# A change to a kernel

A Trainium2 kernel in Tile for eight cores. Each change is traced through the code before it is run; then its result is given, and at the end why.

## The inputs

From the reference program:

~~~python
kernel_name = 'mk_macaron_d1_jaxref_r8_404431'
~~~

The reference program's inputs, by name, type and shape, before any split over the cores:

~~~text
L0_attn_x: bfloat16 [1, 1024, 256]
L0_attn_W_c: bfloat16 [256, 64]
L0_attn_W_cp: bfloat16 [256, 192]
L0_attn_W_qc: bfloat16 [192, 2048]
L0_attn_W_qr: bfloat16 [192, 1024]
L0_attn_W_kc: bfloat16 [64, 2048]
L0_attn_W_kr: bfloat16 [256, 64]
L0_attn_W_v: bfloat16 [64, 2048]
L0_attn_W_o: bfloat16 [2048, 256]
L0_attn_W_idx: bfloat16 [256, 1024]
L0_attn_W_gate: bfloat16 [256, 8]
L0_attn_W_sq: bfloat16 [128, 128]
L0_attn_W_sk: bfloat16 [128, 128]
L0_attn_W_sv: bfloat16 [128, 128]
L0_attn_W_iout: bfloat16 [128, 256]
L0_ffn_gate_w: bfloat16 [8, 256]
L0_ffn_expert_w: bfloat16 [8, 256, 256]
L0_ffn_expert_b: bfloat16 [8, 256]
~~~

## The kernel

This version passes the check below.

~~~python
import numpy as np
import ml_dtypes
import concourse.bass as bass
from concourse import mybir
G = [list(range(8))]
F32, BF, FH = mybir.dt.float32, mybir.dt.bfloat16, mybir.dt.float16
A = mybir.AluOpType
AF = mybir.ActivationFunctionType
AX = mybir.AxisListType
SCALE = 1.0 / np.sqrt(192.0)
NEG = -1.0e30
def input_shard_spec():
    cols = (None, ("core_a", "core_b", "hbm"))
    return {
        "L0_attn_W_qc": cols,
        "L0_attn_W_qr": cols,
        "L0_attn_W_kc": cols,
        "L0_attn_W_v": cols,
        "L0_attn_W_o": (("core_a", "core_b", "hbm"), None),
        "L0_attn_W_idx": cols,
    }
def _as32(a):
    return np.ascontiguousarray(a).view(np.float32)
def _tables():
    inv = 1.0 / 10000.0 ** (np.arange(0, 64, 2).astype(np.float32) / 64)
    fr = np.outer(np.arange(1024, dtype=np.float32), inv)
    cos, sin = np.cos(fr).astype(np.float32), np.sin(fr).astype(np.float32)
    cc = np.concatenate([cos, cos], 1)
    ss = np.concatenate([-sin, sin], 1)
    tab = np.zeros((8, 128, 264), np.float32)
    sel = np.zeros((8, 8, 128), np.float32)
    for r in range(8):
        t = 8 * np.arange(128) + r
        kt = np.zeros((128, 256), np.float16)
        kt[64:, 0:128] = cc[t].T * SCALE
        kt[64:, 128:256] = ss[t].T * SCALE
        tab[r, :, 0:128] = _as32(kt)
        tab[r, :, 128:192] = _as32(np.concatenate([cc[t], ss[t]], 1).astype(np.float16))
        q = 8 * (np.arange(128) % 16) + r
        key = 8 * (np.arange(128) % 16) + np.arange(128) // 16
        mask = np.where(key[None, :] > q[:, None], NEG, 0.0).astype(ml_dtypes.bfloat16)
        tab[r, :, 192:256] = _as32(mask)
        tab[r, :, 256:264] = 128 * np.arange(8)[None, :] + np.arange(128)[:, None]
        sel[r, r, :] = 1.0
    st = np.zeros((128, 128), np.float32)
    st[:, 0:64] = _as32(np.eye(128).astype(ml_dtypes.bfloat16))
    st[:, 64:128] = _as32(np.eye(128).astype(np.float16))
    return tab, sel, st
def kernel(tc, ins, outs):
    nc = tc.nc
    x = ins["L0_attn_x"]
    out = outs[0]
    tab_np, sel_np, st_np = _tables()
    tab_d = nc.inline_tensor(tab_np, name="tabs")
    st_d = nc.inline_tensor(st_np, name="statics")
    sel_d = nc.inline_tensor(sel_np, name="sels")
    with (
        tc.sbuf_pool(name="sb", bufs=1) as sb,
        tc.sbuf_pool(name="wk", bufs=3) as wk,
        tc.psum_pool(name="ps", bufs=2) as ps,
        tc.manual_schedule(),
    ):
        def psS():
            return ps.tile([128, 1024], F32, name="psS", tag="S", bufs=2)
        def psT(dt=FH):
            return ps.tile([128, 512 if dt == F32 else 1024], dt, name="psT", tag="T", bufs=2)
        def psO(dt=F32):
            return ps.tile([128, 512 if dt == F32 else 1024], dt, name="psO", tag="O", bufs=1)
        def psX(dt=F32):
            return ps.tile([128, 512 if dt == F32 else 1024], dt, name="psX", tag="X", bufs=1)
        nc.scalar.preload_act_table_set("natural_log_exp_and_others")
        we = sb.tile([128, 16, 256], BF, name="we")
        wev = ins["L0_ffn_expert_w"].rearrange("e (h o) d -> o (e h) d", h=2)
        def load_we(eng, j):
            eng.dma_start(out=we[:, 4 * j:4 * j + 4, :], in_=wev[:, 4 * j:4 * j + 4, :])
        xb = sb.tile([128, 256], BF, name="xb")
        xv = x[0].rearrange("(k r) d -> k r d", r=8)
        eb = sb.tile([8, 256], BF, name="eb")
        gw = sb.tile([8, 256], BF, name="gw")
        st = sb.tile([128, 128], F32, name="st")
        load_we(nc.sync, 0)
        nc.scalar.dma_start(out=st[:], in_=st_d[:, :])
        load_we(nc.scalar, 1)
        nc.scalar.dma_start(out=gw[:], in_=ins["L0_ffn_gate_w"][:, :])
        nc.scalar.dma_start(out=eb[:], in_=ins["L0_ffn_expert_b"][:, :])
        pid = nc.sync.partition_id()
        mine = bass.ds(pid, 1)
        nc.sync.dma_start(out=xb[:], in_=xv[:, mine, :].rearrange("k a d -> k (a d)"))
        load_we(nc.sync, 2)
        load_we(nc.sync, 3)
        wqc = sb.tile([96, 2, 2, 128], BF, name="wqc")
        nc.scalar.dma_start(out=wqc[:], in_=ins["L0_attn_W_qc"].rearrange("(c p) (g n) -> p c g n", p=96, g=2))
        wkv = sb.tile([64, 2, 2, 128], BF, name="wkv")
        for j, n in enumerate(("L0_attn_W_kc", "L0_attn_W_v")):
            nc.sync.dma_start(out=wkv[:, j], in_=ins[n].rearrange("p (g n) -> p g n", g=2))
        wqr = sb.tile([96, 2, 2, 64], BF, name="wqr")
        nc.sync.dma_start(out=wqr[:], in_=ins["L0_attn_W_qr"].rearrange("(c p) (g n) -> p c g n", p=96, g=2))
        wo = sb.tile([128, 2, 256], BF, name="wo")
        nc.sync.dma_start(out=wo[:], in_=ins["L0_attn_W_o"].rearrange("(g p) n -> p g n", p=128))
        tab = sb.tile([128, 264], F32, name="tab")
        nc.sync.dma_start(out=tab[:], in_=tab_d[mine].rearrange("a p c -> (a p) c"))
        selm = sb.tile([8, 128], F32, name="selm")
        nc.sync.dma_start(out=selm[:], in_=sel_d[mine].rearrange("a p c -> (a p) c"))
        wz = sb.tile([128, 512], BF, name="wz")
        nc.vector.memset(wz[:], 0.0)
        idb = st[:, 0:64].bitcast(BF)
        idh = st[:, 64:128].bitcast(FH)
        idf = sb.tile([128, 128], F32, name="idf")
        nc.gpsimd.tensor_copy(idf[:], idb)
        wk_in = sb.tile([128, 2, 128], BF, name="wk_in")
        nc.gpsimd.dma_start(out=wk_in[:, :, 0:64], in_=ins["L0_attn_W_c"].rearrange("(c p) n -> p c n", p=128))
        nc.gpsimd.dma_start(out=wk_in[:, :, 64:128], in_=ins["L0_attn_W_kr"].rearrange("(c p) n -> p c n", p=128))
        wcp = sb.tile([128, 2, 192], BF, name="wcp")
        nc.gpsimd.dma_start(out=wcp[:], in_=ins["L0_attn_W_cp"].rearrange("(c p) n -> p c n", p=128))
        wgt = sb.tile([128, 2, 8], BF, name="wgt")
        nc.gpsimd.dma_start(out=wgt[:], in_=ins["L0_attn_W_gate"].rearrange("(c p) n -> p c n", p=128))
        wio = sb.tile([128, 128], BF, name="wio")
        widx = sb.tile([128, 2, 128], BF, name="widx")
        wsss = sb.tile([128, 3, 128], BF, name="wsss")
        def late_loads():
            nc.gpsimd.dma_start(out=wio[:], in_=ins["L0_attn_W_iout"][:, 0:128])
            nc.gpsimd.dma_start(out=widx[:], in_=ins["L0_attn_W_idx"].rearrange("(c p) n -> p c n", p=128))
            for j, n in enumerate(("L0_attn_W_sq", "L0_attn_W_sk", "L0_attn_W_sv")):
                nc.gpsimd.dma_start(out=wsss[:, j, :], in_=ins[n][:, :])
        late_loads()
        tokid = tab[:, 256:264]
        ktab = tab[64:128, 0:128].bitcast(FH)
        qtab = tab[:, 128:192].bitcast(FH)
        qcos, qsin = qtab[:, 0:64], qtab[:, 64:128]
        maskb = tab[:, 192:256].bitcast(BF)
        ones128 = sb.tile([128, 128], BF, name="ones128")
        nc.vector.memset(ones128[:], 1.0)
        onesh = sb.tile([8, 128], FH, name="onesh")
        nc.vector.memset(onesh[:], 1.0)
        epst = sb.tile([128, 1], F32, name="epst")
        nc.vector.memset(epst[:], 1e-5)
        V = sb.tile([128, 8, 65], FH, name="V")
        pw = psO()
        def fill(k, n=512):
            for _ in range(k):
                nc.tensor.matmul(pw[:, 0:n], lhsT=wz[:, 0:128], rhs=wz[:, 0:n], start=True, stop=True)
        fill(5)
        fill(1, 256)
        def ln_stats(src, n):
            stats = sb.tile([128, 6], F32, name=f"stats{n}")
            nc.vector.bn_stats(out=stats[:], in_=src)
            mv = sb.tile([128, 2], F32, name=f"mv{n}")
            nc.vector.bn_aggr(out=mv[:], in_=stats[:])
            rstd = sb.tile([128, 1], F32, name=f"rstd{n}")
            nc.scalar.activation(out=rstd[:], in_=mv[:, 1:2], func=AF.Ln, bias=epst[:])
            nc.scalar.activation(out=rstd[:], in_=rstd[:], func=AF.Exp, scale=-0.5)
            return mv, rstd
        def ln_apply(dst, src, mv, rstd):
            nc.vector.tensor_scalar(out=dst, in0=src, scalar1=mv[:, 0:1], scalar2=rstd[:],
                                    op0=A.subtract, op1=A.mult)
        def tr2(src, n, dt=FH):
            p = psT(dt)
            for c in range(2):
                nc.tensor.transpose(p[:, c * 128:(c + 1) * 128], src[:, c * 128:(c + 1) * 128],
                                    idh if dt == FH else idb)
            t = sb.tile([128, 2, 128], dt, name=f"tr{n}")
            nc.vector.tensor_copy(t[:].rearrange("p c t -> p (c t)"), p[:, 0:256])
            return t
        def gating(L, r, n):
            m8 = sb.tile([128, 8], F32, name=f"m8{n}")
            nc.vector.max(out=m8[:], in_=L)
            nm = sb.tile([128, 1], F32, name=f"nm{n}")
            nc.vector.tensor_scalar(out=nm[:], in0=m8[:, 0:1], scalar1=r, scalar2=-1.0, op0=A.mult, op1=A.mult)
            E = sb.tile([128, 8], F32, name=f"E{n}")
            nc.scalar.activation(out=E[:], in_=L, func=AF.Exp, bias=nm[:], scale=r)
            def rest():
                wm = sb.tile([128, 8], F32, name=f"wm{n}")
                den = sb.tile([128, 1], F32, name=f"den{n}")
                nc.vector.scalar_tensor_tensor(out=wm[:], in0=L, scalar=m8[:, 1:2], in1=E[:],
                                               op0=A.is_ge, op1=A.mult, accum_out=den[:])
                nc.vector.reciprocal(out=den[:], in_=den[:])
                w = sb.tile([128, 8], F32, name=f"w{n}")
                nc.vector.tensor_scalar(out=w[:], in0=wm[:], scalar1=den[:], scalar2=0.5, op0=A.mult, op1=A.mult)
                return w
            return rest
        class Moe:
            def __init__(self, n):
                self.n = n
                self.ys = [psS(), None]
                self.t = sb.tile([128, 8, 256], FH, name=f"moet{n}")
                self.acc = psO()
            def src(self, e):
                if self.ys[(e % 4) // 2] is None:
                    self.ys[1] = psS()
                o = 512 * (e % 2) + 256 * (e // 4)
                return self.ys[(e % 4) // 2][:, o:o + 256]
            def dense(self, es, xT):
                for e in es:
                    for c in range(2):
                        nc.tensor.matmul(self.src(e), lhsT=xT[:, c, :], rhs=weT[:, c, 256 * e:256 * e + 256],
                                         start=(c == 0), stop=(c == 1))
            def wh(self, w):
                self.whs = sb.tile([128, 8], FH, name=f"wh{self.n}")
                nc.vector.tensor_copy(self.whs[:], w[:])
            def whT(self):
                p = psX(FH)
                nc.tensor.transpose(p[0:8, 0:128], self.whs[:], idh)
                self.whTs = sb.tile([8, 128], FH, name=f"whT{self.n}")
                nc.vector.tensor_copy(self.whTs[:], p[0:8, 0:128])
            def bias(self, start):
                nc.tensor.matmul(self.acc[:, 0:256], lhsT=self.whTs[:], rhs=eb[:], start=start, stop=False)
            def evac(self, es, w):
                for e in es:
                    if e % 2 == 0:
                        nc.vector.tensor_scalar(out=self.t[:, e, :], in0=self.src(e), scalar1=w[:, e:e + 1],
                                                scalar2=None, op0=A.mult)
                    else:
                        nc.scalar.activation(out=self.t[:, e, :], in_=self.src(e), func=AF.Copy, scale=w[:, e:e + 1])
            def sum(self, es):
                for e in es:
                    nc.tensor.matmul(self.acc[:, 0:256], lhsT=idh, rhs=self.t[:, e, :], start=False, stop=(e == 7))
        weT = sb.tile([128, 2, 2048], BF, name="weT")
        def tr_we(j, ps2):
            for c in range(2):
                for b in range(4):
                    nc.tensor.transpose(ps2[c][:, b * 128:(b + 1) * 128], we[:, 4 * j + b, c * 128:(c + 1) * 128], idb)
        def cp_we(j, c, ps2):
            if c == 0:
                nc.vector.tensor_copy(weT[:, 0, j * 512:(j + 1) * 512], ps2[0][:, 0:512])
            else:
                nc.scalar.copy(out=weT[:, 1, j * 512:(j + 1) * 512], in_=ps2[1][:, 0:512])
        t0 = (psT(BF), psT(BF))
        tr_we(0, t0)
        cp_we(0, 0, t0)
        cp_we(0, 1, t0)
        gwp = psX(BF)
        for c in range(2):
            nc.tensor.transpose(gwp[:, c * 8:(c + 1) * 8], gw[:, c * 128:(c + 1) * 128], idb[0:8, 0:8])
        gwT = sb.tile([128, 2, 8], BF, name="gwT")
        nc.vector.tensor_copy(gwT[:].rearrange("p c t -> p (c t)"), gwp[:, 0:16])
        mv1, r1 = ln_stats(xb[:], "1")
        xT0 = sb.tile([128, 2, 128], BF, name="xT0")
        px = psO(BF)
        for c in range(2):
            nc.tensor.transpose(px[:, c * 128:(c + 1) * 128], xb[:, c * 128:(c + 1) * 128], idb)
        nc.vector.tensor_copy(xT0[:].rearrange("p c t -> p (c t)"), px[:, 0:256])
        lg = psX()
        for c in range(2):
            nc.tensor.matmul(lg[:, 0:8], lhsT=ones128[:], rhs=gwT[:, c, :], start=(c == 0), stop=(c == 1))
        scr = ps.tile([128, 2, 1024], BF, name="scr", tag="S", bufs=2)
        t1 = (scr[:, 0], scr[:, 1])
        tr_we(1, t1)
        for c in range(2):
            nc.tensor.matmul(lg[:, 8:16], lhsT=xT0[:, c, :], rhs=gwT[:, c, :], start=(c == 0), stop=(c == 1))
        lgs = sb.tile([128, 8], F32, name="lgs")
        nc.vector.tensor_copy(lgs[:], lg[:, 0:8])
        nmu = sb.tile([128, 1], F32, name="nmu")
        nc.vector.tensor_scalar(out=nmu[:], in0=mv1[:, 0:1], scalar1=-1.0, scalar2=None, op0=A.mult)
        L1 = sb.tile([128, 8], F32, name="L1")
        nc.vector.scalar_tensor_tensor(out=L1[:], in0=lgs[:], scalar=nmu[:], in1=lg[:, 8:16],
                                       op0=A.mult, op1=A.add)
        xh1 = sb.tile([128, 256], FH, name="xh1")
        ln_apply(xh1[:], xb[:], mv1, r1)
        cp_we(1, 1, t1)
        px = psO(FH)
        for c in range(2):
            nc.tensor.transpose(px[:, c * 128:(c + 1) * 128], xh1[:, c * 128:(c + 1) * 128], idh)
        gate1 = gating(L1[:], r1[:], "1")
        xT1 = sb.tile([128, 2, 128], FH, name="xT1")
        nc.vector.tensor_copy(xT1[:].rearrange("p c t -> p (c t)"), px[:, 0:256])
        cp_we(1, 0, t1)
        t2 = (psT(BF), psT(BF))
        tr_we(2, t2)
        m1 = Moe("1")
        m1.dense((0, 1), xT1)
        cp_we(2, 0, t2)
        cp_we(2, 1, t2)
        w1 = gate1()
        t3 = (psT(BF), psT(BF))
        tr_we(3, t3)
        m1.dense((2, 3), xT1)
        cp_we(3, 0, t3)
        cp_we(3, 1, t3)
        m1.evac((0, 1, 2, 3), w1)
        m1.wh(w1)
        QWm = sb.tile([96, 2, 2, 128], FH, name="QWm")
        for c in range(2):
            nc.gpsimd.tensor_copy(
                QWm[:, c, :, 64:128].rearrange("p h (two j) -> p h two j", two=2),
                wqr[:, c].rearrange("p h (j two) -> p h two j", two=2))
        p = psT(BF)
        for g in range(2):
            for c in range(2):
                nc.tensor.transpose(p[:, (g * 2 + c) * 96:(g * 2 + c + 1) * 96], wqc[:, c, g, :], idb[0:96, 0:96])
        for g in range(2):
            for j in range(2):
                nc.tensor.transpose(p[:, 384 + (g * 2 + j) * 64:384 + (g * 2 + j + 1) * 64], wkv[:, j, g, :],
                                    idb[0:64, 0:64])
        wT = sb.tile([128, 768], BF, name="wT")
        nc.vector.tensor_copy(wT[:, 0:640], p[:, 0:640])
        m1.dense((4, 5), xT1)
        nc.tensor.matmul(m1.acc[:, 0:256], lhsT=idb, rhs=xb[:], start=True, stop=False)
        m1.whT()
        m1.dense((6, 7), xT1)
        m1.sum((0, 1, 2, 3))
        m1.bias(False)
        pa = psX()
        for g in range(2):
            for c in range(2):
                nc.tensor.matmul(pa[0:96, (c * 2 + g) * 64:(c * 2 + g + 1) * 64],
                                 lhsT=wT[:, (g * 2 + c) * 96:(g * 2 + c + 1) * 96],
                                 rhs=wT[:, 384 + g * 128:384 + g * 128 + 64], start=True, stop=True)
        m1.evac((4, 5, 6, 7), w1)
        nc.scalar.copy(out=QWm[:, :, :, 0:64], in_=pa[0:96, 0:256].rearrange("p (c h n) -> p c h n", c=2, h=2))
        m1.sum((4, 5, 6, 7))
        x1p = m1.acc[:, 0:256]
        wkx = sb.tile([128, 2, 192], BF, name="wkx")
        nc.gpsimd.tensor_copy(wkx[:, :, 0:64], wk_in[:, :, 0:64])
        wkr = wk_in[:, :, 64:128].rearrange("p c (j two) -> p c two j", two=2)
        nc.gpsimd.tensor_copy(wkx[:, :, 64:128].rearrange("p c (two j) -> p c two j", two=2), wkr)
        for u in range(2):
            nc.gpsimd.tensor_copy(wkx[:, :, 128 + 32 * u:160 + 32 * u], wkr[:, :, 1 - u, :])
        wg32 = sb.tile([128, 2, 8], F32, name="wg32")
        nc.gpsimd.tensor_copy(wg32[:], wgt[:])
        nc.gpsimd.memset(V[:, :, 64:65], 1.0)
        QW = sb.tile([96, 8, 512], FH, name="QW")
        with tc.collective(replica_groups=G, shared_outs=[QW[:]], sems=1, stream="w") as cc:
            (recv,) = cc.sems
            inc = cc.remote_dma_broadcast_einops(QW[:], QWm[:].rearrange("p c h n -> p (c h n)"),
                                                 remote_sem=recv, repeat="R p f -> S p R f")
            cc.wait_inc(recv, inc, acquire=[QW[:]])
        mv2, r2 = ln_stats(x1p, "2")
        xh2 = sb.tile([128, 256], FH, name="xh2")
        ln_apply(xh2[:], x1p, mv2, r2)
        xT2 = tr2(xh2, "x2")
        x1 = sb.tile([128, 256], F32, name="x1")
        nc.scalar.copy(out=x1[:], in_=x1p)
        pk = psX()
        pkr = psT(F32)
        for c in range(2):
            nc.tensor.matmul(pkr[64:128, 0:128], lhsT=wkx[:, c, 64:128], rhs=xT2[:, c, :], start=(c == 0), stop=(c == 1))
        for c in range(2):
            nc.tensor.matmul(pkr[64:128, 128:256], lhsT=wkx[:, c, 128:192], rhs=xT2[:, c, :],
                             start=(c == 0), stop=(c == 1))
        for c in range(2):
            nc.tensor.matmul(pk[0:64, 0:128], lhsT=wkx[:, c, 0:64], rhs=xT2[:, c, :], start=(c == 0), stop=(c == 1))
        pc = psT(F32)
        cpT = sb.tile([96, 2, 128], FH, name="cpT")
        for m in range(2):
            for c in range(2):
                nc.tensor.matmul(pc[0:96, m * 128:(m + 1) * 128], lhsT=wcp[:, c, m * 96:(m + 1) * 96],
                                 rhs=xT2[:, c, :], start=(c == 0), stop=(c == 1))
        kT = sb.tile([128, 128], FH, name="kT")
        kt1 = sb.tile([128, 2, 128], F32, name="kt1")
        nc.scalar.activation(out=kT[0:64, :], in_=pk[0:64, 0:128], func=AF.Copy, scale=float(SCALE))
        nc.vector.tensor_tensor(out=kt1[64:128].rearrange("p a t -> p (a t)"), in0=pkr[64:128, 0:256], in1=ktab,
                                op=A.mult)
        nc.vector.tensor_tensor(out=kT[64:128, :], in0=kt1[64:128, 0, :], in1=kt1[64:128, 1, :], op=A.add)
        nc.scalar.copy(out=cpT[:].rearrange("p c t -> p (c t)"), in_=pc[0:96, 0:256])
        KA = sb.tile([128, 8, 128], FH, name="KA")
        with tc.collective(replica_groups=G, shared_outs=[KA[:]], sems=1, stream="k") as cc:
            (recv,) = cc.sems
            inc = cc.remote_dma_broadcast_einops(KA[:], kT[:], remote_sem=recv, repeat="R p f -> S p R f")
            cc.wait_inc(recv, inc, acquire=[KA[:]])
        xh32 = sb.tile([128, 256], F32, name="xh32")
        ln_apply(xh32[:], x1[:], mv2, r2)
        p = psX(F32)
        for c in range(2):
            nc.tensor.transpose(p[:, c * 128:(c + 1) * 128], xh32[:, c * 128:(c + 1) * 128], idf[:])
        xT32 = sb.tile([128, 2, 128], F32, name="xT32")
        nc.scalar.copy(out=xT32[:].rearrange("p c t -> p (c t)"), in_=p[:, 0:256])
        pg = psX()
        for c in range(2):
            nc.tensor.matmul(pg[0:8, 0:128], lhsT=wg32[:, c, :], rhs=xT32[:, c, :], start=(c == 0), stop=(c == 1))
        gT = sb.tile([8, 128], F32, name="gT")
        nc.scalar.copy(out=gT[:], in_=pg[0:8, 0:128])
        GA = sb.tile([8, 8, 128], F32, name="GA")
        XA = sb.tile([128, 8, 256], FH, name="XA")
        with tc.collective(replica_groups=G, shared_outs=[GA[:], XA[:]], sems=1, stream="x") as cc:
            (recv,) = cc.sems
            inc = cc.remote_dma_broadcast_einops(GA[:], gT[:], remote_sem=recv, repeat="R p f -> S p R f")
            inc += cc.remote_dma_broadcast_einops(XA[:], xh2[:], remote_sem=recv, repeat="R p f -> S p R f")
            cc.wait_inc(recv, inc, acquire=[GA[:], XA[:]])
        qT = sb.tile([128, 2, 8, 8, 16], FH, name="qT")
        QWv = QW[:].rearrange("p R (c g f) -> p c g R f", c=2, g=2)
        PQ = {}
        def q_mm(g):
            PQ[g] = pq = psS()
            for s in range(2):
                for c in range(2):
                    nc.tensor.matmul(pq[:, s * 512:(s + 1) * 512], lhsT=cpT[:, c, :], rhs=QWv[:, c, g, 4 * s:4 * s + 4, :],
                                     start=(c == 0), stop=(c == 1))
        def q_half(g, s):
            qtok = wk.tile([128, 4, 128], FH, name="qtok")
            nc.scalar.copy(out=qtok[:].rearrange("p h n -> p (h n)"), in_=PQ[g][:, s * 512:(s + 1) * 512])
            qv = qtok[:, :, 64:128]
            t1 = wk.tile([128, 4, 64], FH, name="qt1")
            t2 = wk.tile([128, 4, 64], FH, name="qt2")
            nc.vector.tensor_tensor(out=t1[:], in0=qv, in1=qcos.unsqueeze(1).to_broadcast([128, 4, 64]), op=A.mult)
            for u in range(2):
                nc.vector.tensor_tensor(
                    out=t2[:, :, 32 * u:32 * u + 32], in0=qv[:, :, 32 * (1 - u):32 * (1 - u) + 32],
                    in1=qsin[:, 32 * u:32 * u + 32].unsqueeze(1).to_broadcast([128, 4, 32]), op=A.mult)
            nc.vector.tensor_tensor(out=qv, in0=t1[:], in1=t2[:], op=A.add)
            pt = psT()
            for h in range(4):
                nc.tensor.transpose(pt[:, h * 128:(h + 1) * 128], qtok[:, h, :], idh)
            src = pt[:, 0:512].rearrange("p (h i q) -> p h i q", h=4, i=8)
            dst = qT[:, g, :, 4 * s:4 * s + 4, :].rearrange("p i h q -> p h i q")
            if s == 0:
                nc.vector.tensor_copy(dst, src)
            else:
                nc.scalar.copy(out=dst, in_=src)
        KR = sb.tile([64, 8, 8, 16], FH, name="KR")
        nc.gpsimd.tensor_copy(KR[:], KA[0:64].rearrange("p R (i k) -> p i R k", k=16))
        x1h = sb.tile([128, 2, 256], BF, name="x1h")
        nc.gpsimd.tensor_copy(x1h[:, 0, :], x1[:])
        nc.gpsimd.tensor_tensor(out=x1h[:, 1, :], in0=x1[:], in1=x1h[:, 0, :], op=A.subtract)
        def values():
            pv = psX(FH)
            for i in range(8):
                nc.tensor.transpose(pv[:, i * 64:(i + 1) * 64], KR[:, i].rearrange("p R k -> p (R k)"), idh[0:64, 0:64])
            nc.vector.tensor_copy(V[:, :, 0:64], pv[:, 0:512].rearrange("p (i d) -> p i d", i=8))
        Mm = sb.tile([128, 256], FH, name="Mm")
        Nr = sb.tile([128, 256], FH, name="Nr")
        MA = sb.tile([128, 8, 256], FH, name="MA")
        def out_weights():
            p = psX(BF)
            nc.tensor.transpose(p[:, 0:128], wio[:], idb)
            nc.scalar.copy(out=wT[:, 640:768], in_=p[:, 0:128])
            pm = psX()
            for g in range(2):
                nc.tensor.matmul(pm[64 * g:64 * g + 64, 0:256], lhsT=wT[:, 384 + g * 128 + 64:384 + g * 128 + 128],
                                 rhs=wo[:, g, :], start=True, stop=True)
            for g in range(2):
                nc.tensor.matmul(pm[:, 256:512], lhsT=wT[:, 640:768], rhs=wo[:, g, :], start=(g == 0), stop=(g == 1))
            nc.scalar.activation(out=Mm[:], in_=pm[:, 0:256], func=AF.Copy, scale=float(1.0 / SCALE))
            nc.scalar.copy(out=Nr[:], in_=pm[:, 256:512])
            with tc.collective(replica_groups=G, shared_outs=[MA[:]], sems=1, stream="m") as cc:
                (recv,) = cc.sems
                inc = cc.remote_dma_broadcast_einops(MA[:], Mm[:], remote_sem=recv, repeat="R p f -> S p R f")
                cc.wait_inc(recv, inc, acquire=[MA[:]])
        flat = GA[:].rearrange("p R k -> p (R k)")
        C = {}
        def idx0():
            C["t8"] = t8 = sb.tile([8, 8], F32, name="t8")
            nc.vector.max(out=t8[:], in_=flat)
        def idx1():
            ti = sb.tile([8, 8], mybir.dt.uint32, name="ti")
            nc.vector.max_index(out=ti[:], in_max=C["t8"][:], in_values=flat)
            tf = sb.tile([8, 8], F32, name="tf")
            nc.vector.tensor_copy(tf[:], ti[:])
            C["pi"] = pi = psX()
            nc.tensor.matmul(pi[:, 0:8], lhsT=selm[:], rhs=tf[:], start=True, stop=True)
        def idx2():
            tib = sb.tile([128, 8], F32, name="tib")
            nc.vector.tensor_copy(tib[:], C["pi"][:, 0:8])
            oh = sb.tile([128, 8, 8], FH, name="oh")
            nc.vector.tensor_tensor(out=oh[:], in0=tokid.unsqueeze(2).to_broadcast([128, 8, 8]),
                                    in1=tib[:].unsqueeze(1).to_broadcast([128, 8, 8]), op=A.is_equal)
            C["px"] = px = psX()
            for c in range(2):
                for R in range(8):
                    nc.tensor.matmul(px[:, c * 8:c * 8 + 8], lhsT=XA[:, R, c * 128:(c + 1) * 128], rhs=oh[:, R, :],
                                     start=(R == 0), stop=(R == 7))
        def idx3():
            xsT = sb.tile([128, 2, 8], FH, name="xsT")
            nc.vector.tensor_copy(xsT[:].rearrange("p c k -> p (c k)"), C["px"][:, 0:16])
            C["p2"] = p2 = psX()
            for c in range(2):
                nc.tensor.matmul(p2[:, 0:8], lhsT=widx[:, c, :], rhs=xsT[:, c, :], start=(c == 0), stop=(c == 1))
        def idx4():
            selT = sb.tile([128, 8], FH, name="selT")
            nc.vector.tensor_copy(selT[:], C["p2"][:, 0:8])
            C["p3"] = p3 = psX()
            for j in range(2):
                nc.tensor.matmul(p3[:, 8 * j:8 * j + 8], lhsT=wsss[:, j, :], rhs=selT[:], start=True, stop=True)
            nc.tensor.matmul(p3[0:8, 128:256], lhsT=selT[:], rhs=wsss[:, 2, :], start=True, stop=True)
        def idx5():
            sqk = sb.tile([128, 16], FH, name="sqk")
            nc.vector.tensor_copy(sqk[:], C["p3"][:, 0:16])
            C["sv"] = sv = sb.tile([8, 128], FH, name="sv")
            nc.vector.tensor_copy(sv[:], C["p3"][0:8, 128:256])
            C["p4"] = p4 = psX()
            nc.tensor.matmul(p4[0:8, 0:8], lhsT=sqk[:, 0:8], rhs=sqk[:, 8:16], start=True, stop=True)
        def idx6():
            isd = float(1.0 / np.sqrt(128.0))
            smx = sb.tile([8, 1], F32, name="smx")
            nc.vector.tensor_reduce(out=smx[:], in_=C["p4"][0:8, 0:8], axis=AX.X, op=A.max, negate=True)
            nc.vector.tensor_scalar(out=smx[:], in0=smx[:], scalar1=isd, scalar2=None, op0=A.mult)
            C["sP"] = sP = sb.tile([8, 8], FH, name="sP")
            C["sl"] = sl = sb.tile([8, 1], F32, name="sl")
            nc.scalar.activation(out=sP[:], in_=C["p4"][0:8, 0:8], func=AF.Exp, bias=smx[:], scale=isd,
                                 accum_out=sl[:])
        def idx7():
            sl = C["sl"]
            nc.vector.reciprocal(out=sl[:], in_=sl[:])
            slb = sb.tile([8, 1], FH, name="slb")
            nc.vector.tensor_scalar(out=slb[:], in0=sl[:], scalar1=0.125, scalar2=None, op0=A.mult)
            C["p5"] = p5 = psX()
            nc.tensor.matmul(p5[0:8, 0:1], lhsT=C["sP"][:], rhs=slb[:], start=True, stop=True)
        def idx8():
            su = sb.tile([8, 1], FH, name="su")
            nc.vector.tensor_copy(su[:], C["p5"][0:8, 0:1])
            C["p6"] = p6 = psX()
            nc.tensor.matmul(p6[:, 0:1], lhsT=C["sv"][:], rhs=su[:], start=True, stop=True)
        def idx9():
            sbT = sb.tile([128, 1], FH, name="sbT")
            nc.vector.tensor_copy(sbT[:], C["p6"][:, 0:1])
            C["p7"] = p7 = psX()
            nc.tensor.matmul(p7[0:1, 0:256], lhsT=sbT[:], rhs=Nr[:], start=True, stop=True)
        CA = sb.tile([8, 256], FH, name="CA")
        def idx10():
            cR = sb.tile([1, 256], FH, name="cR")
            nc.vector.tensor_copy(cR[:], C["p7"][0:1, 0:256])
            with tc.collective(replica_groups=G, shared_outs=[CA[:]], sems=1, stream="c") as cc:
                (recv,) = cc.sems
                inc = cc.remote_dma_broadcast_einops(CA[:], cR[:], remote_sem=recv, repeat="R p f -> S (R p) f")
                cc.wait_inc(recv, inc, acquire=[CA[:]])
        idx_steps = [idx0, idx1, idx2, idx3, idx4, idx5, idx6, idx7, idx8, idx9, idx10]
        KAv = KA[:].rearrange("p R (i k) -> p i R k", k=16)
        OT = sb.tile([128, 8, 8, 16], FH, name="OT")
        PO = psO()
        units = [(7, (0,)), (6, (0,)), (7, (1,)), (6, (1,)), (5, (0,)), (5, (1,)), (4, (0,)), (4, (1,)),
                 (3, (0, 1)), (2, (0, 1)), (1, (0, 1)), (0, (0, 1))]
        S, P, NM, PTP, PTS = {}, {}, {}, {}, {}
        def st_qk(u):
            i, gs = units[u]
            S[u] = s = psS()
            nb = (i + 4) // 4
            for g in gs:
                o = 512 * g if len(gs) == 2 else 0
                lq = qT[:, g, i].rearrange("p h q -> p (h q)")
                for b in range(nb):
                    hi = min(4 * b + 4, i + 1)
                    nc.tensor.matmul(s[:, o + 512 * b:o + 128 * hi], lhsT=lq, rhs=KAv[:, 4 * b:hi],
                                     start=True, stop=(b != nb - 1))
                nc.tensor.matmul(s[:, o + 128 * i:o + 128 * i + 128], lhsT=idb, rhs=maskb, start=False, stop=True)
        def st_max(u):
            i, gs = units[u]
            nk = 128 * (i + 1)
            NM[u] = nm = wk.tile([128, 2], F32, name="nmx")
            if len(gs) == 2:
                nc.vector.tensor_reduce(out=nm[:], in_=S[u][:].rearrange("p (g k) -> p g k", g=2)[:, :, 0:nk],
                                        axis=AX.X, op=A.max, negate=True)
            else:
                nc.vector.tensor_reduce(out=nm[:, 0:1], in_=S[u][:, 0:nk], axis=AX.X, op=A.max, negate=True)
        def st_exp(u):
            i, gs = units[u]
            nk = 128 * (i + 1)
            P[u] = pp = wk.tile([128, 1024], FH, name="P")
            for n, g in enumerate(gs):
                o = 512 * n
                nc.scalar.activation(out=pp[:, o:o + nk], in_=S[u][:, o:o + nk], func=AF.Exp, bias=NM[u][:, n:n + 1])
        def st_tr(u):
            i, gs = units[u]
            nk = 128 * (i + 1)
            PTP[u] = pt = psT()
            for n in range(len(gs)):
                for j in range(i + 1):
                    nc.tensor.transpose(pt[:, n * nk + j * 128:n * nk + (j + 1) * 128],
                                        P[u][:, 512 * n + j * 128:512 * n + (j + 1) * 128], idh)
        def st_pt(u):
            i, gs = units[u]
            w = 128 * (i + 1) * len(gs)
            PTS[u] = PT = wk.tile([128, 1024], FH, name="PT")
            if u in (9, 11):
                nc.vector.tensor_copy(PT[:, 0:w], PTP[u][:, 0:w])
            else:
                nc.scalar.copy(out=PT[:, 0:w], in_=PTP[u][:, 0:w])
        def st_pv(u):
            i, gs = units[u]
            nk = 128 * (i + 1)
            po = PO[:, 256 * (i % 2):256 * (i % 2) + 256]
            for n, g in enumerate(gs):
                for j in range(i + 1):
                    nc.tensor.matmul(po[:, 128 * g:128 * g + 65], lhsT=PTS[u][:, n * nk + j * 128:n * nk + (j + 1) * 128],
                                     rhs=V[:, j, :], start=(j == 0), stop=(j == i))
        OS = {}
        def norm(u):
            i, gs = units[u]
            if gs[-1] == 0:
                return
            pov = PO[:, 256 * (i % 2):256 * (i % 2) + 256].rearrange("p (g d) -> p g d", g=2)
            rl = wk.tile([128, 2], F32, name="rl")
            nc.vector.reciprocal(out=rl[:], in_=pov[:, :, 64])
            OS[u] = osb = wk.tile([128, 2, 64], FH, name="osb")
            nc.vector.tensor_tensor(out=osb[:], in0=pov[:, :, 0:64],
                                    in1=rl[:].unsqueeze(2).to_broadcast([128, 2, 64]), op=A.mult)
        def norm2(u):
            i, gs = units[u]
            if u not in OS:
                return
            pot = psT()
            nc.tensor.transpose(pot[:, 0:128], OS[u][:].rearrange("p g d -> p (g d)"), idh)
            nc.scalar.copy(out=OT[:, :, i, :], in_=pot[:, 0:128].rearrange("p (h q) -> p h q", h=8))
        def idx(k=1):
            for _ in range(k):
                if idx_steps:
                    idx_steps.pop(0)()
        n = len(units)
        out_weights()
        q_mm(0)
        q_half(0, 0)
        q_half(0, 1)
        q_mm(1)
        st_qk(0)
        q_half(1, 0)
        st_max(0)
        q_half(1, 1)
        st_qk(1)
        st_exp(0)
        st_max(1)
        for u in range(n):
            if u + 1 < n:
                st_exp(u + 1)
            if u + 2 < n:
                st_qk(u + 2)
            st_tr(u)
            if u == 0:
                values()
            if u >= 2:
                norm(u - 2)
                idx()
            if u + 2 < n:
                st_max(u + 2)
            st_pt(u)
            if u >= 1:
                st_pv(u - 1)
            if u >= 2:
                norm2(u - 2)
            if u >= 4:
                idx()
        st_pv(n - 1)
        norm(n - 2)
        norm2(n - 2)
        norm(n - 1)
        norm2(n - 1)
        idx(20)
        pout = psX()
        for k in range(2):
            nc.tensor.matmul(pout[:, 0:256], lhsT=idb, rhs=x1h[:, k, :], start=(k == 0), stop=False)
        nc.tensor.matmul(pout[:, 0:256], lhsT=onesh[:], rhs=CA[:], start=False, stop=False)
        for R in range(8):
            nc.tensor.matmul(pout[:, 0:256], lhsT=OT[:, R].rearrange("p i q -> p (i q)"), rhs=MA[:, R, :],
                             start=False, stop=(R == 7))
        x2p = pout[:, 0:256]
        mv3, r3 = ln_stats(x2p, "3")
        xh3 = sb.tile([128, 256], FH, name="xh3")
        ln_apply(xh3[:], x2p, mv3, r3)
        xT3 = tr2(xh3, "x3")
        x2 = sb.tile([128, 256], F32, name="x2")
        nc.scalar.copy(out=x2[:], in_=x2p)
        lg2 = psT(F32)
        for c in range(2):
            nc.tensor.matmul(lg2[:, 0:8], lhsT=xT3[:, c, :], rhs=gwT[:, c, :], start=(c == 0), stop=(c == 1))
        L2 = sb.tile([128, 8], F32, name="L2")
        nc.vector.tensor_copy(L2[:], lg2[:, 0:8])
        gate2 = gating(L2[:], 1.0, "2")
        m2 = Moe("2")
        m2.dense((0, 1, 2, 3), xT3)
        w2 = gate2()
        m2.wh(w2)
        m2.evac((0, 1), w2)
        m2.whT()
        m2.evac((2, 3), w2)
        m2.dense((4, 5), xT3)
        m2.bias(True)
        m2.sum((0, 1))
        m2.dense((6, 7), xT3)
        m2.sum((2, 3))
        m2.evac((4, 5, 6, 7), w2)
        m2.sum((4, 5, 6, 7))
        yo = sb.tile([128, 256], BF, name="yo")
        nc.vector.tensor_tensor(out=yo[:], in0=m2.acc[:, 0:256], in1=x2[:], op=A.add)
        ov = out[0].rearrange("(k r) d -> k r d", r=8)
        YA = sb.tile([128, 8, 256], BF, name="YA")
        for h in range(2):
            sl = slice(64 * h, 64 * h + 64)
            with tc.collective(replica_groups=G, shared_outs=[YA[sl]], sems=1, stream=f"y{h}") as cc:
                (recv,) = cc.sems
                inc = cc.remote_dma_broadcast_einops(YA[sl], yo[sl], remote_sem=recv, repeat="R p f -> S p R f")
                cc.wait_inc(recv, inc, acquire=[YA[sl]])
        for h in range(2):
            sl = slice(64 * h, 64 * h + 64)
            (nc.sync, nc.scalar)[h].dma_start(out=ov[sl], in_=YA[sl])
~~~

## The check

Each version is built for the chip and then run in the instruction-level simulator with its race detector on. The run must end, and the outputs must be finite and agree with the reference within bounds. A version can fail by a data race, a semaphore race, a deadlock, NaN or inf, wrong values, a read of memory that it has not written, or a refusal by the build. The simulator fills memory that was never written with NaN and refuses most reads of bytes that still belong to an earlier tile. Tile gives a tile its slot at its first write; tiles of one tag take their slots in the order in which the code first writes them, while other ready work may be reordered; a deadlock over slots is found when the kernel is built.

## Change 1, to the kernel above

~~~diff
--- before.py
+++ after.py
@@ -136,9 +136,10 @@
         nc.vector.memset(epst[:], 1e-5)
         V = sb.tile([128, 8, 65], FH, name="V")
         pw = psO()
-        def fill(k, n=512):
+        def fill(k, n=512, to=None):
+            to = pw[:, 0:n] if to is None else to
             for _ in range(k):
-                nc.tensor.matmul(pw[:, 0:n], lhsT=wz[:, 0:128], rhs=wz[:, 0:n], start=True, stop=True)
+                nc.tensor.matmul(to, lhsT=wz[:, 0:128], rhs=wz[:, 0:to.shape[-1]], start=True, stop=True)
         fill(5)
         fill(1, 256)
         def ln_stats(src, n):
@@ -153,6 +154,8 @@
         def ln_apply(dst, src, mv, rstd):
             nc.vector.tensor_scalar(out=dst, in0=src, scalar1=mv[:, 0:1], scalar2=rstd[:],
                                     op0=A.subtract, op1=A.mult)
+        def ps_fill():
+            return psS()[:, 0:512]
         def tr2(src, n, dt=FH):
             p = psT(dt)
             for c in range(2):
@@ -293,22 +296,40 @@
                                     idb[0:64, 0:64])
         wT = sb.tile([128, 768], BF, name="wT")
         nc.vector.tensor_copy(wT[:, 0:640], p[:, 0:640])
+        spare = m1.acc[:, 256:512]
+        fill(3, to=spare)
         m1.dense((4, 5), xT1)
         nc.tensor.matmul(m1.acc[:, 0:256], lhsT=idb, rhs=xb[:], start=True, stop=False)
-        m1.whT()
-        m1.dense((6, 7), xT1)
-        m1.sum((0, 1, 2, 3))
-        m1.bias(False)
         pa = psX()
         for g in range(2):
             for c in range(2):
                 nc.tensor.matmul(pa[0:96, (c * 2 + g) * 64:(c * 2 + g + 1) * 64],
                                  lhsT=wT[:, (g * 2 + c) * 96:(g * 2 + c + 1) * 96],
                                  rhs=wT[:, 384 + g * 128:384 + g * 128 + 64], start=True, stop=True)
-        m1.evac((4, 5, 6, 7), w1)
+        m1.dense((6, 7), xT1)
+        m1.evac((4,), w1)
+        m1.evac((5,), w1)
         nc.scalar.copy(out=QWm[:, :, :, 0:64], in_=pa[0:96, 0:256].rearrange("p (c h n) -> p c h n", c=2, h=2))
-        m1.sum((4, 5, 6, 7))
+        m1.evac((6, 7), w1)
+        m1.sum((0, 1, 2, 3))
+        m1.whT()
+        p = psT(BF)
+        nc.tensor.transpose(p[:, 0:128], wio[:], idb)
+        m1.sum((4, 5))
+        m1.bias(False)
+        m1.sum((6, 7))
         x1p = m1.acc[:, 0:256]
+        Mm = sb.tile([128, 256], FH, name="Mm")
+        Nr = sb.tile([128, 256], FH, name="Nr")
+        MA = sb.tile([128, 8, 256], FH, name="MA")
+        nc.scalar.copy(out=wT[:, 640:768], in_=p[:, 0:128])
+        pm = psX()
+        pn = psT(F32)
+        for g in range(2):
+            nc.tensor.matmul(pm[64 * g:64 * g + 64, 0:256], lhsT=wT[:, 384 + g * 128 + 64:384 + g * 128 + 128],
+                             rhs=wo[:, g, :], start=True, stop=True)
+        for g in range(2):
+            nc.tensor.matmul(pn[:, 0:256], lhsT=wT[:, 640:768], rhs=wo[:, g, :], start=(g == 0), stop=(g == 1))
         wkx = sb.tile([128, 2, 192], BF, name="wkx")
         nc.gpsimd.tensor_copy(wkx[:, :, 0:64], wk_in[:, :, 0:64])
         wkr = wk_in[:, :, 64:128].rearrange("p c (j two) -> p c two j", two=2)
@@ -324,12 +345,17 @@
             inc = cc.remote_dma_broadcast_einops(QW[:], QWm[:].rearrange("p c h n -> p (c h n)"),
                                                  remote_sem=recv, repeat="R p f -> S p R f")
             cc.wait_inc(recv, inc, acquire=[QW[:]])
+        fill(4, to=ps_fill())
         mv2, r2 = ln_stats(x1p, "2")
+        nc.scalar.activation(out=Mm[:], in_=pm[:, 0:256], func=AF.Copy, scale=float(1.0 / SCALE))
+        with tc.collective(replica_groups=G, shared_outs=[MA[:]], sems=1, stream="m") as cc:
+            (recv,) = cc.sems
+            inc = cc.remote_dma_broadcast_einops(MA[:], Mm[:], remote_sem=recv, repeat="R p f -> S p R f")
+            cc.wait_inc(recv, inc, acquire=[MA[:]])
         xh2 = sb.tile([128, 256], FH, name="xh2")
         ln_apply(xh2[:], x1p, mv2, r2)
         xT2 = tr2(xh2, "x2")
-        x1 = sb.tile([128, 256], F32, name="x1")
-        nc.scalar.copy(out=x1[:], in_=x1p)
+        nc.scalar.copy(out=Nr[:], in_=pn[:, 0:256])
         pk = psX()
         pkr = psT(F32)
         for c in range(2):
@@ -357,38 +383,45 @@
             (recv,) = cc.sems
             inc = cc.remote_dma_broadcast_einops(KA[:], kT[:], remote_sem=recv, repeat="R p f -> S p R f")
             cc.wait_inc(recv, inc, acquire=[KA[:]])
+        x1 = sb.tile([128, 256], F32, name="x1")
         xh32 = sb.tile([128, 256], F32, name="xh32")
-        ln_apply(xh32[:], x1[:], mv2, r2)
-        p = psX(F32)
-        for c in range(2):
-            nc.tensor.transpose(p[:, c * 128:(c + 1) * 128], xh32[:, c * 128:(c + 1) * 128], idf[:])
         xT32 = sb.tile([128, 2, 128], F32, name="xT32")
-        nc.scalar.copy(out=xT32[:].rearrange("p c t -> p (c t)"), in_=p[:, 0:256])
-        pg = psX()
-        for c in range(2):
-            nc.tensor.matmul(pg[0:8, 0:128], lhsT=wg32[:, c, :], rhs=xT32[:, c, :], start=(c == 0), stop=(c == 1))
         gT = sb.tile([8, 128], F32, name="gT")
-        nc.scalar.copy(out=gT[:], in_=pg[0:8, 0:128])
         GA = sb.tile([8, 8, 128], F32, name="GA")
         XA = sb.tile([128, 8, 256], FH, name="XA")
-        with tc.collective(replica_groups=G, shared_outs=[GA[:], XA[:]], sems=1, stream="x") as cc:
-            (recv,) = cc.sems
-            inc = cc.remote_dma_broadcast_einops(GA[:], gT[:], remote_sem=recv, repeat="R p f -> S p R f")
-            inc += cc.remote_dma_broadcast_einops(XA[:], xh2[:], remote_sem=recv, repeat="R p f -> S p R f")
-            cc.wait_inc(recv, inc, acquire=[GA[:], XA[:]])
+        gp = {}
+        def gates1():
+            gp[0] = p = psX(F32)
+            for c in range(2):
+                nc.tensor.transpose(p[:, c * 128:(c + 1) * 128], xh32[:, c * 128:(c + 1) * 128], idf[:])
+        def gates2():
+            nc.scalar.copy(out=xT32[:].rearrange("p c t -> p (c t)"), in_=gp[0][:, 0:256])
+        def gates3():
+            gp[1] = pg = psX()
+            for c in range(2):
+                nc.tensor.matmul(pg[0:8, 0:128], lhsT=wg32[:, c, :], rhs=xT32[:, c, :], start=(c == 0), stop=(c == 1))
+        def gates4():
+            nc.scalar.copy(out=gT[:], in_=gp[1][0:8, 0:128])
+            with tc.collective(replica_groups=G, shared_outs=[GA[:], XA[:]], sems=1, stream="x") as cc:
+                (recv,) = cc.sems
+                inc = cc.remote_dma_broadcast_einops(GA[:], gT[:], remote_sem=recv, repeat="R p f -> S p R f")
+                inc += cc.remote_dma_broadcast_einops(XA[:], xh2[:], remote_sem=recv, repeat="R p f -> S p R f")
+                cc.wait_inc(recv, inc, acquire=[GA[:], XA[:]])
         qT = sb.tile([128, 2, 8, 8, 16], FH, name="qT")
         QWv = QW[:].rearrange("p R (c g f) -> p c g R f", c=2, g=2)
         PQ = {}
-        def q_mm(g):
-            PQ[g] = pq = psS()
-            for s in range(2):
-                for c in range(2):
-                    nc.tensor.matmul(pq[:, s * 512:(s + 1) * 512], lhsT=cpT[:, c, :], rhs=QWv[:, c, g, 4 * s:4 * s + 4, :],
-                                     start=(c == 0), stop=(c == 1))
-        def q_half(g, s):
-            qtok = wk.tile([128, 4, 128], FH, name="qtok")
+        QT = {}
+        def q_mm(g, s):
+            if s == 0:
+                PQ[g] = psS()
+            for c in range(2):
+                nc.tensor.matmul(PQ[g][:, s * 512:(s + 1) * 512], lhsT=cpT[:, c, :], rhs=QWv[:, c, g, 4 * s:4 * s + 4, :],
+                                 start=(c == 0), stop=(c == 1))
+        def q_evac(g, s):
+            QT[g, s] = qtok = wk.tile([128, 4, 128], FH, name="qtok", bufs=4)
             nc.scalar.copy(out=qtok[:].rearrange("p h n -> p (h n)"), in_=PQ[g][:, s * 512:(s + 1) * 512])
-            qv = qtok[:, :, 64:128]
+        def q_rope(g, s):
+            qv = QT[g, s][:, :, 64:128]
             t1 = wk.tile([128, 4, 64], FH, name="qt1")
             t2 = wk.tile([128, 4, 64], FH, name="qt2")
             nc.vector.tensor_tensor(out=t1[:], in0=qv, in1=qcos.unsqueeze(1).to_broadcast([128, 4, 64]), op=A.mult)
@@ -397,44 +430,24 @@
                     out=t2[:, :, 32 * u:32 * u + 32], in0=qv[:, :, 32 * (1 - u):32 * (1 - u) + 32],
                     in1=qsin[:, 32 * u:32 * u + 32].unsqueeze(1).to_broadcast([128, 4, 32]), op=A.mult)
             nc.vector.tensor_tensor(out=qv, in0=t1[:], in1=t2[:], op=A.add)
-            pt = psT()
+        def q_tr(g, s):
+            QT[g, s, "p"] = pt = psT()
             for h in range(4):
-                nc.tensor.transpose(pt[:, h * 128:(h + 1) * 128], qtok[:, h, :], idh)
-            src = pt[:, 0:512].rearrange("p (h i q) -> p h i q", h=4, i=8)
+                nc.tensor.transpose(pt[:, h * 128:(h + 1) * 128], QT[g, s][:, h, :], idh)
+        def q_cp(g, s, eng):
+            src = QT[g, s, "p"][:, 0:512].rearrange("p (h i q) -> p h i q", h=4, i=8)
             dst = qT[:, g, :, 4 * s:4 * s + 4, :].rearrange("p i h q -> p h i q")
-            if s == 0:
+            if eng == "v":
                 nc.vector.tensor_copy(dst, src)
             else:
                 nc.scalar.copy(out=dst, in_=src)
         KR = sb.tile([64, 8, 8, 16], FH, name="KR")
         nc.gpsimd.tensor_copy(KR[:], KA[0:64].rearrange("p R (i k) -> p i R k", k=16))
-        x1h = sb.tile([128, 2, 256], BF, name="x1h")
-        nc.gpsimd.tensor_copy(x1h[:, 0, :], x1[:])
-        nc.gpsimd.tensor_tensor(out=x1h[:, 1, :], in0=x1[:], in1=x1h[:, 0, :], op=A.subtract)
         def values():
             pv = psX(FH)
             for i in range(8):
                 nc.tensor.transpose(pv[:, i * 64:(i + 1) * 64], KR[:, i].rearrange("p R k -> p (R k)"), idh[0:64, 0:64])
             nc.vector.tensor_copy(V[:, :, 0:64], pv[:, 0:512].rearrange("p (i d) -> p i d", i=8))
-        Mm = sb.tile([128, 256], FH, name="Mm")
-        Nr = sb.tile([128, 256], FH, name="Nr")
-        MA = sb.tile([128, 8, 256], FH, name="MA")
-        def out_weights():
-            p = psX(BF)
-            nc.tensor.transpose(p[:, 0:128], wio[:], idb)
-            nc.scalar.copy(out=wT[:, 640:768], in_=p[:, 0:128])
-            pm = psX()
-            for g in range(2):
-                nc.tensor.matmul(pm[64 * g:64 * g + 64, 0:256], lhsT=wT[:, 384 + g * 128 + 64:384 + g * 128 + 128],
-                                 rhs=wo[:, g, :], start=True, stop=True)
-            for g in range(2):
-                nc.tensor.matmul(pm[:, 256:512], lhsT=wT[:, 640:768], rhs=wo[:, g, :], start=(g == 0), stop=(g == 1))
-            nc.scalar.activation(out=Mm[:], in_=pm[:, 0:256], func=AF.Copy, scale=float(1.0 / SCALE))
-            nc.scalar.copy(out=Nr[:], in_=pm[:, 256:512])
-            with tc.collective(replica_groups=G, shared_outs=[MA[:]], sems=1, stream="m") as cc:
-                (recv,) = cc.sems
-                inc = cc.remote_dma_broadcast_einops(MA[:], Mm[:], remote_sem=recv, repeat="R p f -> S p R f")
-                cc.wait_inc(recv, inc, acquire=[MA[:]])
         flat = GA[:].rearrange("p R k -> p (R k)")
         C = {}
         def idx0():
@@ -559,7 +572,7 @@
             i, gs = units[u]
             w = 128 * (i + 1) * len(gs)
             PTS[u] = PT = wk.tile([128, 1024], FH, name="PT")
-            if u in (9, 11):
+            if u in (3, 5, 7, 9, 11):
                 nc.vector.tensor_copy(PT[:, 0:w], PTP[u][:, 0:w])
             else:
                 nc.scalar.copy(out=PT[:, 0:w], in_=PTP[u][:, 0:w])
@@ -589,22 +602,46 @@
             pot = psT()
             nc.tensor.transpose(pot[:, 0:128], OS[u][:].rearrange("p g d -> p (g d)"), idh)
             nc.scalar.copy(out=OT[:, :, i, :], in_=pot[:, 0:128].rearrange("p (h q) -> p h q", h=8))
-        def idx(k=1):
-            for _ in range(k):
-                if idx_steps:
-                    idx_steps.pop(0)()
+        def idx(ks):
+            for k in ks:
+                idx_steps[k]()
+        SCHED = {(1, 0): (0,), (2, 0): (1,), (3, 0): (2,), (3, 1): (3,), (4, 0): (4,), (4, 1): (5,), (5, 0): (6,),
+                 (6, 1): (7,), (7, 0): (8,), (7, 1): (9,), (8, 0): (10,)}
         n = len(units)
-        out_weights()
-        q_mm(0)
-        q_half(0, 0)
-        q_half(0, 1)
-        q_mm(1)
+        q_mm(0, 0)
+        q_evac(0, 0)
+        ln_apply(xh32[:], x1p, mv2, r2)
+        gates1()
+        q_mm(0, 1)
+        q_rope(0, 0)
+        q_evac(0, 1)
+        q_tr(0, 0)
+        gates2()
+        q_mm(1, 0)
+        q_cp(0, 0, "v")
+        q_evac(1, 0)
+        q_rope(0, 1)
+        gates3()
+        q_mm(1, 1)
+        q_tr(0, 1)
+        q_cp(0, 1, "s")
+        q_evac(1, 1)
+        q_rope(1, 0)
+        gates4()
         st_qk(0)
-        q_half(1, 0)
+        q_tr(1, 0)
         st_max(0)
-        q_half(1, 1)
+        q_cp(1, 0, "s")
+        q_rope(1, 1)
         st_qk(1)
+        q_tr(1, 1)
+        values()
+        nc.scalar.copy(out=x1[:], in_=x1p)
+        x1h = sb.tile([128, 2, 256], BF, name="x1h")
+        nc.gpsimd.tensor_copy(x1h[:, 0, :], x1[:])
+        nc.gpsimd.tensor_tensor(out=x1h[:, 1, :], in0=x1[:], in1=x1h[:, 0, :], op=A.subtract)
         st_exp(0)
+        q_cp(1, 1, "s")
         st_max(1)
         for u in range(n):
             if u + 1 < n:
@@ -612,11 +649,9 @@
             if u + 2 < n:
                 st_qk(u + 2)
             st_tr(u)
-            if u == 0:
-                values()
             if u >= 2:
                 norm(u - 2)
-                idx()
+            idx(SCHED.get((u, 0), ()))
             if u + 2 < n:
                 st_max(u + 2)
             st_pt(u)
@@ -624,14 +659,12 @@
                 st_pv(u - 1)
             if u >= 2:
                 norm2(u - 2)
-            if u >= 4:
-                idx()
+            idx(SCHED.get((u, 1), ()))
         st_pv(n - 1)
         norm(n - 2)
         norm2(n - 2)
         norm(n - 1)
         norm2(n - 1)
-        idx(20)
         pout = psX()
         for k in range(2):
             nc.tensor.matmul(pout[:, 0:256], lhsT=idb, rhs=x1h[:, k, :], start=(k == 0), stop=False)
@@ -670,12 +703,11 @@
         nc.vector.tensor_tensor(out=yo[:], in0=m2.acc[:, 0:256], in1=x2[:], op=A.add)
         ov = out[0].rearrange("(k r) d -> k r d", r=8)
         YA = sb.tile([128, 8, 256], BF, name="YA")
-        for h in range(2):
-            sl = slice(64 * h, 64 * h + 64)
-            with tc.collective(replica_groups=G, shared_outs=[YA[sl]], sems=1, stream=f"y{h}") as cc:
-                (recv,) = cc.sems
-                inc = cc.remote_dma_broadcast_einops(YA[sl], yo[sl], remote_sem=recv, repeat="R p f -> S p R f")
-                cc.wait_inc(recv, inc, acquire=[YA[sl]])
-        for h in range(2):
-            sl = slice(64 * h, 64 * h + 64)
-            (nc.sync, nc.scalar)[h].dma_start(out=ov[sl], in_=YA[sl])
+        halves = [slice(0, 64), slice(64, 128)]
+        with tc.collective(replica_groups=G, shared_outs=[YA[h] for h in halves], sems=2, stream="y") as cc:
+            incs = [cc.remote_dma_broadcast_einops(YA[h], yo[h], remote_sem=sem, repeat="R p f -> S p R f")
+                    for h, sem in zip(halves, cc.sems)]
+            for h, sem, inc in zip(halves, cc.sems, incs):
+                cc.wait_inc(sem, inc, acquire=[YA[h]])
+        for h, eng in zip(halves, (nc.sync, nc.scalar)):
+            eng.dma_start(out=ov[h], in_=YA[h])
~~~

### Trace

1. Inventory of the diff.
 - `fill` gains `to`; `ps_fill` returns an S-tag view, 512 fp32 columns.
 - Moe 1: three fills into `m1.acc[:, 256:512]`; `pa` (X) moves before `dense((6, 7))`; `whT`, `sum` and `bias` are reordered; the `wio` transpose (T), `pm` (X) and `pn` (T) move here from `out_weights`.
 - After the w collective: `fill(4, to=ps_fill())`, `Mm` and stream m; `Nr` is copied from `pn`; the `x1` copy moves later.
 - Gates become `gates1`–`gates4` (X tag, stream x).
 - Queries split into `q_mm`, `q_evac`, `q_rope`, `q_tr`, `q_cp`; `qtok` gets bufs=4.
 - `values()` precedes the loop; `x1h` moves; `st_pt` uses VectorE for u = 3, 5, 7 too; the idx steps follow `SCHED`.
 - The y collectives merge into one with two semaphores.

2. Do the fills into `spare` damage the accumulation? `m1.acc` is [128,512] F32, one 2 KiB bank, and the Trainium skill's PSUM page says that a starting matmul clears the written bits of the whole bank. The fills come before `lhsT=idb, rhs=xb[:], start=True`; TensorE's matmuls run in program order. Everything later in columns 0:256 has start=False until `sum((6, 7))` stops at e=7, so no second start lands inside the group. Columns 256:512 are never read. The shapes agree: rhs is `wz[:, 0:256]` and `to` is 256 wide. The O slot's earlier tile `px` is last read by the `xT1` copy, emitted well before.

3. Is every addend still made before it is summed? `evac` 4, 5, 6, 7 precedes `sum((0, 1, 2, 3))`, `sum((4, 5))` and `sum((6, 7))`, and `whs` comes from `m1.wh(w1)` above. `whT` writes `whTs` before `bias(False)`. All eight experts, the residual and the bias appear once each.

4. X tag, one slot: `pa`, whT's `p`, `pm`, `pk`, gates1 `p`, gates3 `pg`, `pv`, `pi`, and on. The transpose in whT waits for the `QWm` copy of `pa` on ScalarE; that copy sits after evac 5 alone, and dense 4, 5 and the `pa` matmuls are ahead on TensorE. `pm` waits for the `whTs` copy, behind evac 4 and 6 on VectorE, whose dense matmuls are issued earlier. `pk` waits for the `Mm` activation, emitted before it. `pg` follows `gates2`, and `pv` follows `gates4`, which reads `pg`. Each last reader is emitted ahead of the next first writer, leaving no cycle.

5. T tag, two slots: wqc `p`, wio `p`, `pn`, tr2's `p`, `pkr`, `pc`. `pn` reuses the wqc tile, read by the `wT[:, 0:640]` copy. tr2 reuses wio's, read by the `wT[:, 640:768]` copy. `pkr` reuses `pn`: is it read by then? `nc.scalar.copy(out=Nr[:], in_=pn[:, 0:256])` stands before `pkr = psT(F32)`, so yes. Then come the four query tiles: q_tr(1,0) needs `q_cp(0, 0, "v")`, and q_tr(1,1) needs `q_cp(0, 1, "s")`, both emitted above. `st_tr(0)` needs q_cp(1,0) and `st_tr(1)` needs q_cp(1,1), emitted before the loop.

6. S tag, two slots: scr, ys0, ys1, fill, PQ0, PQ1, S0, S1. The fill tile takes ys0's slot after evac 0, 1, 4, 5. PQ0 takes ys1's after evac 2, 3, 6, 7. PQ1 follows the write-only fill on the same in-order TensorE. S0 waits for q_evac(0,1), S1 for q_evac(1,1); both precede their `st_qk`. PSUM totals 4+2+1+1 = 8 banks.

7. Does a moved read find its bytes? `xh32` now reads `x1p`, live PSUM, with `mv2` and `r2` written. `x1` is copied after `values()`, before `x1h` reads it. `m1.acc` must survive until then: PO's first write is `st_pv(0)` in trip u=1, after that copy. `wT[:, 640:768]` is written before `pn` uses it; `Nr` before idx9; `MA` before `pout`. `KR` is emitted before `values()`.

8. Queries: four `qtok` tiles in four slots (4 × 1 KiB, 1 KiB more per partition than before). `q_rope` edits columns 64:128 in place before `q_tr` reads; each (g, s) gets evac, rope, tr and cp exactly once. qT group 0 is complete before `st_qk(0)`: q_cp(0,0) and q_cp(0,1) are above it. `st_qk(1)` is unit (6, (0,)), again group 0. Unit 2 is the first with g=1, run at u=0, after q_cp(1,1).

9. idx schedule: keys (1,0) to (8,0) hold 0 to 10, once each and ascending; n = 12 visits all. At u=1, idx0 reads `GA`, acquired in `gates4`. At (3,0) and (3,1), idx2 then idx3 keep the single X slot in turn. idx10 at (8,0) fills `CA` before `pout`. Dropping `idx(20)` loses nothing.

10. `st_pt` on VectorE for u=3: width 896, u=7: 640, fp16 read from PSUM and written to SBUF, which VectorE may do. Could it block VectorE? It waits for `st_tr(3)`, fed by `st_exp(3)` from the preceding trip, which needs `st_max(3)`, earlier on VectorE. No loop forms.

11. Collectives: w, m, k, x, c, y. Does any core wait for a peer before sending what that peer needs? `Mm` depends on local weights, `kT` on local `x1p`, and `gT` on local `xh32`, and all cores run the same order. In y each half has its own semaphore, `wait_inc(sem, inc, acquire=[YA[h]])`, and each output DMA reads the half acquired. The internals of `sems=2` are not printed; the Trainium skill does not say, and the printed lines show one sender set per semaphore.

12. No fault has been found. The riskiest new access is the fill in the accumulator's bank, closed by the later `start=True` identity matmul. The next is `x1p` held longer, closed by the `x1` copy ahead of `st_pv(0)`. The forecast is a pass, with the remaining doubt in unseen collective code.

Verdict before the run: it passes the check (chance of passing: 83 in 100).

### Result

The version passed the check.

## Why change 1 passed

A near version read memory that it had not written, or went out of bounds:

~~~text
concourse.bass_interp.WorkerFailure: Worker process crashed during simulation: 1 (exit code 1), 2 (exit code 1), 4 (exit code 1), 5 (exit code 1), 6 (exit code 1)
Worker 1 raised RuntimeError: Attempt to read data for sbuf tensor x1_407 (id: 66) accessed memory that's uninitialized
(The other workers' errors are in this exception's `raised`, and on stderr.)
~~~

From that version to this one:

~~~diff
--- before.py
+++ after.py
@@ -444,7 +444,4 @@
         KR = sb.tile([64, 8, 8, 16], FH, name="KR")
         nc.gpsimd.tensor_copy(KR[:], KA[0:64].rearrange("p R (i k) -> p i R k", k=16))
-        x1h = sb.tile([128, 2, 256], BF, name="x1h")
-        nc.gpsimd.tensor_copy(x1h[:, 0, :], x1[:])
-        nc.gpsimd.tensor_tensor(out=x1h[:, 1, :], in0=x1[:], in1=x1h[:, 0, :], op=A.subtract)
         def values():
             pv = psX(FH)
@@ -641,4 +638,7 @@
         values()
         nc.scalar.copy(out=x1[:], in_=x1p)
+        x1h = sb.tile([128, 2, 256], BF, name="x1h")
+        nc.gpsimd.tensor_copy(x1h[:, 0, :], x1[:])
+        nc.gpsimd.tensor_tensor(out=x1h[:, 1, :], in0=x1[:], in1=x1h[:, 0, :], op=A.subtract)
         st_exp(0)
         q_cp(1, 1, "s")
~~~

The riskiest place is the late `nc.scalar.copy(out=x1[:], in_=x1p)`. Change 1 moves it from just after `xT2` to after `values()`, so every reader of `x1` must follow it in the code. Only the two `x1h` lines read `x1`, since `ln_apply(xh32[:], x1p, mv2, r2)` now takes the PSUM accumulator. Both lines stand directly below the copy, so the dependency tracker sees a write and then reads, and orders GpSimd behind ScalarE.

The near version keeps `nc.gpsimd.tensor_copy(x1h[:, 0, :], x1[:])` beside `KR`, above the copy. In the code's order no write of `x1` precedes that read, so there is nothing to wait for. The message names `x1_407` as uninitialized. It does not print the instruction, but the two `x1h` lines are the only readers of `x1`, and the diff moves just them. In the kernel before change 1 the same lines were safe, because the `x1` copy already stood above them.

The deciding rule, that a read waits only for writes traced before it, comes from Tile's tracking of accesses; the message shows its result.

The copy's source also holds: `x1p` lies in the O slot, and its next tile, `PO`, is first written by `st_pv(0)` in trip u=1, after the copy.

The trace in hindsight. The forecast was right. Step 7 decided it: "`x1` is copied after `values()`, before `x1h` reads it" is exactly where the near version differs, and the same step kept `x1p` alive until `st_pv(0)`. Recounted: 8 PSUM banks, 1 KiB more for `qtok`, widths 896 and 640, and idx steps 0 to 10 once each all agree. Step 11 left the internals of `sems=2` open; the simulator run settles that doubt for this checker. A run on the chip is not run.

To carry over. When the only write of a buffer is moved later in a Tile kernel, find every read of that buffer and check that each now stands below the write in the code, including reads by other engines.
